# Moving the second residual add and the final layernorm scaling of each token tile from VectorE to GpSimd

A Trainium2 kernel in raw Bass, reviewed for correctness before it was run.

## The reference

~~~python
import numpy as np
import jax
import jax.numpy as jnp
def _softmax(x, axis=-1):
    return jax.nn.softmax(x, axis=axis)
def _gelu(x):
    return jax.nn.gelu(x, approximate=True)
def _silu(x):
    return jax.nn.silu(x)
def _sigmoid(x):
    return jax.nn.sigmoid(x)
def _layernorm(x, axis=-1, eps=1e-05):
    m = jnp.mean(x, axis=axis, keepdims=True)
    v = jnp.var(x, axis=axis, keepdims=True)
    return (x - m) / jnp.sqrt(v + eps)
def _scatter_add(tgt, idx, src, axis=0):
    return tgt.at[idx].add(src)
def _segment_sum(src, seg, n):
    return jax.ops.segment_sum(src, seg, n)
kernel_name = 'mk_seq_postln_d1_jaxref_r8_f908d2'
def setup_inputs(seed: int=0):
    np.random.seed(seed)
    _w = jnp.asarray
    def _L0_attn_setup():
        import jax, jax.numpy as jnp
        import numpy as np
        B, S, H, N, D = (2, 256, 128, 16, 64)
        PAD = -30000.0
        key = jax.random.key(seed)
        kx, kqkv, kout, krpe = jax.random.split(key, 4)
        x = jax.random.normal(kx, (B, S, H), jnp.float32)
        qkv = jax.random.normal(kqkv, (H, 3, N, D), jnp.float32) * H ** (-0.5)
        out_w = jax.random.normal(kout, (N, D, H), jnp.float32) * (N * D) ** (-0.5)
        rpe_bias = jax.random.normal(krpe, (N, S), jnp.float32) * 0.02
        return {'x': x, 'qkv': qkv, 'out_w': out_w, 'rpe_bias': rpe_bias}
    _L0_attn_in = _L0_attn_setup()
    def _L0_ffn_setup():
        import jax, jax.numpy as jnp
        import numpy as np
        DIM = 128
        def _reference_tuple_inner(x, W_r, W_k, W_v, mu_r, mu_k):
            B, T, C = x.shape
            x_prev = jnp.concatenate([jnp.zeros((B, 1, C), x.dtype), x[:, :-1, :]], axis=1)
            xr = mu_r * x + (1.0 - mu_r) * x_prev
            xk = mu_k * x + (1.0 - mu_k) * x_prev
            r = jax.nn.sigmoid(jnp.einsum('btc,dc->btd', xr, W_r))
            k = jnp.einsum('btc,dc->btd', xk, W_k)
            k_act = jnp.square(jax.nn.relu(k))
            out = r * jnp.einsum('btc,dc->btd', k_act, W_v)
            new_state = x[:, -1, :]
            return (out, new_state)
        key = jax.random.key(seed)
        ks = jax.random.split(key, 6)
        B, T, C = (8, 256, DIM)
        x = jax.random.normal(ks[0], (B, T, C), dtype=jnp.float32)
        s = 1.0 / np.sqrt(C)
        W_r = jax.random.uniform(ks[1], (C, C), jnp.float32, -s, s)
        W_k = jax.random.uniform(ks[2], (C, C), jnp.float32, -s, s)
        W_v = jax.random.uniform(ks[3], (C, C), jnp.float32, -s, s)
        mu_r = jax.random.uniform(ks[4], (C,), jnp.float32)
        mu_k = jax.random.uniform(ks[5], (C,), jnp.float32)
        return {'x': x, 'W_r': W_r, 'W_k': W_k, 'W_v': W_v, 'mu_r': mu_r, 'mu_k': mu_k}
    _L0_ffn_in = _L0_ffn_setup()
    _d = {'L0_attn_x': _L0_attn_in['x'], 'L0_attn_qkv': _L0_attn_in['qkv'], 'L0_attn_out_w': _L0_attn_in['out_w'], 'L0_attn_rpe_bias': _L0_attn_in['rpe_bias'], 'L0_ffn_W_r': _L0_ffn_in['W_r'], 'L0_ffn_W_k': _L0_ffn_in['W_k'], 'L0_ffn_W_v': _L0_ffn_in['W_v'], 'L0_ffn_mu_r': _L0_ffn_in['mu_r'], 'L0_ffn_mu_k': _L0_ffn_in['mu_k']}
    _x0 = _d['L0_attn_x']
    _d['L0_attn_x'] = jax.random.normal(jax.random.fold_in(jax.random.key(seed), 1), (4, 1024, 128), dtype=_x0.dtype)
    del _x0
    return _d
def reference(L0_attn_x, L0_attn_qkv, L0_attn_out_w, L0_attn_rpe_bias, L0_ffn_W_r, L0_ffn_W_k, L0_ffn_W_v, L0_ffn_mu_r, L0_ffn_mu_k):
    def _L0_attn_ref(x, qkv, out_w, rpe_bias):
        import jax, jax.numpy as jnp
        import numpy as np
        B, S, H, N, D = (2, 256, 128, 16, 64)
        PAD = -30000.0
        q, k, v = jnp.einsum('bsx,xMnd->Mbnsd', x, qkv)
        s = x.shape[1]
        a = jnp.einsum('bnsd,bntd->bnst', q, k) * q.shape[-1] ** (-0.5)
        cum = jnp.cumsum(rpe_bias[:, :s], axis=-1)
        rel = jnp.arange(s)[:, None] - jnp.arange(s)[None, :]
        bias = jnp.where(rel >= 0, cum[:, jnp.clip(rel, 0)], PAD)
        a = jax.nn.softmax(a + bias, axis=-1)
        mix = jnp.einsum('bnst,bntd->bnsd', a, v)
        return jnp.einsum('bnsd,ndx->bsx', mix, out_w)
    def _L0_ffn_ref(x, W_r, W_k, W_v, mu_r, mu_k):
        import jax, jax.numpy as jnp
        import numpy as np
        DIM = 128
        def _reference_tuple_inner(x, W_r, W_k, W_v, mu_r, mu_k):
            B, T, C = x.shape
            x_prev = jnp.concatenate([jnp.zeros((B, 1, C), x.dtype), x[:, :-1, :]], axis=1)
            xr = mu_r * x + (1.0 - mu_r) * x_prev
            xk = mu_k * x + (1.0 - mu_k) * x_prev
            r = jax.nn.sigmoid(jnp.einsum('btc,dc->btd', xr, W_r))
            k = jnp.einsum('btc,dc->btd', xk, W_k)
            k_act = jnp.square(jax.nn.relu(k))
            out = r * jnp.einsum('btc,dc->btd', k_act, W_v)
            new_state = x[:, -1, :]
            return (out, new_state)
        return _reference_tuple_inner(x, W_r, W_k, W_v, mu_r, mu_k)[0]
    x = L0_attn_x
    x = _layernorm(x + _L0_attn_ref(x, L0_attn_qkv, L0_attn_out_w, L0_attn_rpe_bias), axis=-1)
    x = _layernorm(x + _L0_ffn_ref(x, L0_ffn_W_r, L0_ffn_W_k, L0_ffn_W_v, L0_ffn_mu_r, L0_ffn_mu_k), axis=-1)
    return x
_drawn_inputs = setup_inputs
def setup_inputs(seed=0):
    import zlib
    import numpy as np
    out = dict(_drawn_inputs(seed))
    spreads = {}
    factors = {'L0_attn_rpe_bias': 6.542, 'L0_ffn_W_r': 3.161, 'L0_ffn_mu_r': 6.247}
    for name, (base, spread) in spreads.items():
        noise = np.random.default_rng([zlib.crc32(name.encode()), seed]).standard_normal(out[name].shape)
        drawn = base * np.exp(spread * noise) if base else spread * noise
        out[name] = jnp.asarray(drawn.astype(out[name].dtype))
    for name, factor in factors.items():
        out[name] = (out[name] * factor).astype(out[name].dtype)
    return out
~~~

## The kernel before

This version passed the check below.

Parts that the change does not touch are left out, as marked.

~~~python
import concourse.bass as bass
from concourse import mybir
from contextlib import ExitStack
F32 = mybir.dt.float32
F32R = mybir.dt.float32r
ALU = mybir.AluOpType
ACT = mybir.ActivationFunctionType
BATCH, SEQ, C = 4, 1024, 128
HEADS, D, SPAN = 16, 64, 256
P = 128
PAIRS = HEADS // 2
PAIR_STEPS = BATCH * PAIRS
TILES = SEQ // P
GROUP = 4
NEAR = SPAN + P
FAR = SEQ - NEAR
BANK = 512
SHORTEST = 256
MASKED = 30000.0
EPS = 1e-5
SCALE = -(D ** -0.5)
ROWS = [(h, i) for g in range(TILES // GROUP) for h in range(2) for i in range(GROUP * g, GROUP * g + GROUP)]
NROWS = len(ROWS)
LEAD = 4
PSLOTS = 8
def bank_list():
    out = []
    for r, (_, i) in enumerate(ROWS):
        for b0 in range(0, i + 1, 4):
            out.append((r, b0, min(4, i + 1 - b0)))
    return out
def score_at(r):
    if r < NROWS // 2:
        return BANK * (r % 4)
    width = P * (ROWS[r][1] + 1)
    return SEQ * (r % 2) + ((SEQ - width) // 2 if width - BANK < SHORTEST else 0)
def score_end(r):
    return score_at(r) + P * (ROWS[r][1] + 1 if ROWS[r][1] >= GROUP else GROUP)
def rows_since(r):
    return next(k for k in range(1, NROWS)
                if score_at((r - k) % NROWS) < score_end(r) and score_at(r) < score_end((r - k) % NROWS))
BANKS = bank_list()
NBANKS = len(BANKS)
EVACUATOR = "010110010100010101110111"
def evacuated(engine, k):
    return sum(int(c) == engine for c in EVACUATOR[:k + 1])
EVACUATED = [evacuated(engine, NBANKS) for engine in range(2)]
PROJ_SLOTS = (2, 3, 5, 7, 10, 15)
NPROJ = len(PROJ_SLOTS)
OUT_PROJ, LN1_RSTD, LN1 = 0, 1, 2
X1_T, SHIFT = 4, 4
X1_BANK = 4
LATE_SLOT = 8
RK_PROJ, GATE = 9, 11
V_PROJ, LN2_RSTD, LN2 = 12, 15, 15
TILE_MATMULS = (OUT_PROJ, RK_PROJ, V_PROJ)
WIDE = 4
MIX_FAR = (2, 5)
MIX_NEAR = 11
TILE_LAG = PAIRS + 1
CH = 13
INV_READY = (4, 13)
INV_BANK = (5, 21)
def build(nc, x, qkv, out_w, rpe, w_r, w_k, w_v, mu_r, mu_k, out):
    seq_d = nc.dram_tensor("bias_by_distance", (HEADS, 4 * P), F32, kind="Internal").ap()
    toeplitz = bass.AP(seq_d.tensor, 0, [[4 * P, HEADS], [1, P], [1, NEAR]])
    mix_d = nc.dram_tensor("mix_transposed", (PAIR_STEPS, P, SEQ), F32, kind="Internal").ap()
    inv_d = nc.dram_tensor("inverse_sums", (2, 2, 2 * GROUP, P), F32, kind="Internal").ap()
    xt_d = nc.dram_tensor("x_transposed", (BATCH, P, SEQ), F32, kind="Internal").ap()
    x_tiles = x.rearrange("b (t p) c -> p (b t) c", p=P)
    x_rows = x.rearrange("b s c -> (b s) c")
    out_rows = out.rearrange("b s c -> (b s) c")
    qkv_pairs = qkv.rearrange("c m (r h) d -> r c m (h d)", h=2)
    wo_pairs = out_w.rearrange("(r h) d c -> (h d) r c", h=2)
    with ExitStack() as ctx:
        def sb(name, shape, dt=F32):
            return ctx.enter_context(nc.sbuf_tensor(name, shape, dt))
        def ps(name, shape):
            return ctx.enter_context(nc.psum_tensor(name, shape, F32))
        def sem(name):
            return ctx.enter_context(nc.semaphore(name))
        ident = sb("ident", [P, P])
        wo = sb("wo", [P, PAIRS, C])
        w_t = sb("w_t", [P, 3, C])
        mu = sb("mu", [P, 4])
        eps = sb("eps", [P, 1])
        one = sb("one", [P, 1])
        x_cur = sb("x_cur", [P, SEQ])
        w_cur = [sb(f"w_cur{a}", [P, 3, P]) for a in range(2)]
        q_hi, q_lo, k_hi, k_lo = (sb(n, [P, SEQ], F32R) for n in ("q_hi", "q_lo", "k_hi", "k_lo"))
        v_pair = [sb(f"v_pair{a}", [P, TILES, P]) for a in range(2)]
        stacks = [sb(f"stacks{a}", [P, 6, SEQ], F32R) for a in range(2)]
        table = [sb(f"table{a}", [P, 2, SEQ]) for a in range(2)]
# ... lines 94 to 103 left out
        y1 = sb("y1", [P, C])
        o_tile = sb("o_tile", [P, C])
        x1 = sb("x1", [P, C])
        x1_t = sb("x1_t", [P, 1 + SEQ])
        shift = sb("shift", [P, 2, P])
        xr_t = sb("xr_t", [P, P])
        xk_t = sb("xk_t", [P, P])
        gate1, k_act, y2 = xr_t, xk_t, y1
        y3, gate = shift[:, 0, :], shift[:, 1, :]
        stats = sb("stats", [P, 2, 6])
# ... lines 114 to 203 left out
        def _(sp):
            sp.dma_start(rpe_in, rpe).then_inc(s_in_rpe, 16)
            sp.dma_start(x_in[:, 0:TILES, :], x_tiles[:, 0:TILES, :]).then_inc(s_in_x[0], 16)
            sp.dma_start(w_cur[0][:, :, :], qkv_pairs[0, :, :, :]).then_inc(s_w[0], 16)
            sp.dma_start(x_in[:, TILES:, :], x_tiles[:, TILES:, :]).then_inc(s_in_x[1], 16)
            def stack_q(n, h, done, cols=slice(0, SEQ)):
                own, dst = slice(D * h, D * h + D), q_st(h, n)
# ... lines 211 to 234 left out
            stack_k(0, 0, s_stack[0], second)
            sp.wait_ge(s_xt, BATCH - 1)
            for b in range(1, BATCH):
                sp.dma_start(xt_d[b, :, :], x_t[b - 1]).then_inc(s_xt_dram, 16)
# ... lines 239 to 241 left out
            def load_x_transposed(b):
                sp.wait_ge(s_proj, NPROJ * PAIRS * b)
                if b == 1:
                    sp.wait_ge(s_xt_dram, 16 * (BATCH - 1))
                sp.dma_start(x_cur[:, :], xt_d[b, :, :]).then_inc(s_x, 16)
            def store_mix(n, g):
# ... lines 248 to 260 left out
            def tile_loads(e):
                sp.wait_ge(s_chain, CH * e + 1)
                sp.dma_start(x_res[:, :], x_rows[e * P:e * P + P, :]).then_inc(s_xres, 16)
                for g in range(2):
                    sp.wait_ge(s_mix_d[g], 16 * PAIRS * (e // TILES + 1) + 16)
                tiles = mix_d.rearrange("(b r) d (t s) -> b t d r s", r=PAIRS, s=P)
                sp.dma_start(mix_tile[:, :, :], tiles[e // TILES, e % TILES, :, :, :]).then_inc(s_mixt, 16)
            def tile_store(e):
                sp.wait_ge(s_chain, CH * e + 2 * CH)
                sp.dma_start(out_rows[e * P:e * P + P, :], o_tile[:, :]).then_inc(s_store, 16)
            def load_mix_last(first, end):
                for g in range(2):
                    sp.wait_ge(s_mix_d[g], 16 * (PAIR_STEPS - PAIRS + end) + 16)
                for k in range(first, end):
                    sp.dma_start(mix_last[k], mix_d[PAIR_STEPS - PAIRS + k, :, :]).then_inc(last["mix_loaded"], 16)
            def step(n, prev, tile_too, more):
                if more and n > 0:
# ... lines 278 to 290 left out
                else:
                    sp.wait_ge(s_x, 16 * BATCH)
                    sp.wait_ge(s_proj, NPROJ * PAIR_STEPS)
                    sp.dma_start(x_last, x_tiles[:, TILES * (BATCH - 1):, :]).then_inc(last["x_loaded"], 16)
                    sp.wait_ge(s_biased, NROWS * n + 2)
                    load_mix_last(0, PAIRS - 2)
# ... lines 297 to 306 left out
                if not more:
                    load_mix_last(PAIRS - 2, PAIRS - 1)
                store_mix(n, 0) if more else None
                store_inverse(n, 1)
                if (n + 2) % PAIRS == 0 and n + 2 < PAIR_STEPS:
                    load_x_transposed((n + 2) // PAIRS)
                if tile_too:
                    tile_store(n - TILE_LAG)
            drive(step)
            spread_inverse(PAIR_STEPS - 1, 1)
            tile_store(PAIR_STEPS - TILE_LAG)
            for w in range(TILES // WIDE):
                sp.wait_ge(last["out"], w + 1)
                sp.dma_start(out.rearrange("b (t p) c -> b p t c", p=P)[BATCH - 1, :, WIDE * w:WIDE * (w + 1), :],
                             o_l[:, WIDE * P * w:WIDE * P * (w + 1)].rearrange("p (t c) -> p t c", c=C))\
                    .then_inc(last["stored"], 16)
            sp.wait_ge(last["stored"], 16 * TILES // WIDE)
            sp.wait_ge(s_store, 16 * (BATCH - 1) * TILES + 16)
        @block.gpsimd
        def _(pool):
            pool.memset(ident[:, :], 0.0).then_inc(s_const, 1)
            pool.wait_ge(s_const, 1)
            pool.affine_select(out=ident[:, :], in_=ident[:, :], compare_op=ALU.not_equal, fill=1.0, base=0,
                               pattern=[[-1, P]], channel_multiplier=1).then_inc(s_const, 1)
            pool.memset(above, 1.0).then_inc(s_const, 1)
            pool.wait_ge(s_const, 3)
            pool.affine_select(out=above, in_=above, compare_op=ALU.is_gt, fill=0.0, base=0,
                               pattern=[[P, 2], [-1, SPAN]], channel_multiplier=1).then_inc(s_const, 1)
            for a in range(2):
                pool.memset(table[a][:, :, NEAR:], 0.0).then_inc(s_zero, 1)
            pool.memset(x1_t[:, 0:1], 0.0).then_inc(s_zero, 1)
            pool.memset(eps[:, :], EPS).then_inc(s_zero, 1)
            pool.memset(one[:, :], 1.0).then_inc(s_zero, 1)
            for w in range(TILES // WIDE):
                cols = columns(w)
                pool.wait_ge(last["relu_k"], w + 1)
                nc.gpsimd.tensor_tensor(k_l[:, cols], k_l[:, cols], k_l[:, cols], ALU.mult)\
                    .then_inc(last["k_squared"], 1)
        @block.scalar
        def _(act):
            nc.scalar.preload_act_table_set("natural_log_exp_and_others")
            for a, w in enumerate((w_r, w_k, w_v)):
                act.dma_start(w_raw[:, a, :], w).then_inc(s_in_w, 16)
            act.dma_start(w_cur[1][:, :, :], qkv_pairs[1, :, :, :]).then_inc(s_w[1], 16)
            for a, m in enumerate((mu_r, mu_k)):
                act.dma_start(mu[:, a:a + 1], m.rearrange("(c a) -> c a", a=1)).then_inc(s_in_mu, 16)
            act.dma_start(wo[:, :, :], wo_pairs).then_inc(s_in_w, 16)
            def copy_x(b):
                act.wait_ge(s_setup_t, b + 2)
                nc.scalar.activation(x_t[b - 1], ps_s[0], ACT.Copy).then_inc(s_xt, 1)
            def project(m, c):
                if c == 0 and m > 0:
                    if m == 1:
                        act.wait_ge(s_first, 96)
                    for h in range(2):
                        act.wait_ge(s_stack[h], 96 * m)
                act.wait_ge(s_proj, NPROJ * m + c + 1)
                if c < 4:
                    which, at = chunk_of(m, c)
                    dst, scale = ((q_hi, SCALE), (k_hi, 1.0))[which]
                    half = slice(512 * at, 512 * at + 512)
                    nc.scalar.activation(dst[:, half], proj_bank(m, c), ACT.Copy, scale=scale).then_inc(s_hi, 1)
                else:
                    half = slice(4 * (c - 4), 4 * (c - 4) + 4)
                    if c == 4 and m >= 2:
                        act.wait_ge(s_pv, 2 * m)
                    nc.scalar.activation(v_pair[m % 2][:, half, :],
                                         proj_bank(m, c).rearrange("p (t d) -> p t d", d=P), ACT.Copy).then_inc(s_v, 1)
            def exps(n, r):
                width = P * (ROWS[r][1] + 1)
                act.wait_ge(s_biased, NROWS * n + r + 3)
                if n > 0 and r % (2 * GROUP) == 0:
# ... lines 379 to 382 left out
            def evacuate(n, k, tile_too):
# ... lines 384 to 387 left out
                if n == 0 and r == 3 * GROUP:
                    act.wait_ge(s_xt_dram, 16 * (BATCH - 1))
                act.wait_ge(s_tr, NBANKS * (n + 1) + k + 1)
                if k == X1_BANK and tile_too:
                    at = 1 + (n - TILE_LAG) % TILES * P
                    nc.scalar.activation(x1_t[:, at:at + P], ps_t[k % 2][:, P:2 * P], ACT.Copy).then_inc(s_x1t, 1)
                if k == INV_BANK[1]:
# ... lines 395 to 397 left out
                nc.scalar.activation(pt[h][g][:, b0:b0 + nb, P * (i % GROUP):P * (i % GROUP) + P],
                                     ps_t[k % 2][:, 0:nb * P].rearrange("p (b s) -> p b s", s=P),
                                     ACT.Copy).then_inc(s_ev[1], 1)
            def tile_step(n, slot):
                e = n - TILE_LAG
                for which, at in ((0, LN1_RSTD), (1, LN2_RSTD)):
                    if slot == at:
                        act.wait_ge(s_chain, CH * (e + 1) + (3 if which == 0 else 12))
                        nc.scalar.activation(lnv[:, which:which + 1], mv[:, which, 1:2], ACT.Ln,
                                             bias=eps[:, 0:1]).then_inc(s_ln, 1)
                        act.wait_ge(s_ln, 2 * e + which + 1)
                        nc.scalar.activation(rstd[:, which:which + 1], lnv[:, which:which + 1], ACT.Exp,
                                             scale=-0.5).then_inc(s_rstd, 1)
                if slot == RK_PROJ:
                    act.wait_ge(s_e6, e + 1)
                    nc.scalar.activation(gate, ps_m[:, 0:P], ACT.Exp, scale=-1.0)
                    nc.scalar.activation(k_act[:, :], ps_m[:, P:2 * P], ACT.Relu).then_inc(s_sig, 1)
            act.wait_ge(s_setup_t, 2)
            nc.scalar.activation(x_cur[:, SEQ // 2:], ps_s[0][:, SEQ // 2:], ACT.Copy).then_inc(s_x, 16)
# ... lines 417 to 442 left out
            def ln_rstd(which, w):
                tiles = slice(WIDE * w, WIDE * (w + 1))
                act.wait_ge(last[f"mv{which + 1}"], w + 1)
                nc.scalar.activation(lnv_l[:, which, tiles], mv_l[:, which, tiles, 1], ACT.Ln, bias=eps[:, 0:1])\
                    .then_inc(last[f"ln{which + 1}"], 1)
                act.wait_ge(last[f"ln{which + 1}"], w + 1)
                nc.scalar.activation(rstd_l[:, which, tiles], lnv_l[:, which, tiles], ACT.Exp, scale=-0.5)\
                    .then_inc(last[f"rstd{which + 1}"], 1)
            def copy_x1(w):
                cols = columns(w)
                act.wait_ge(s_chain, CH * ((BATCH - 1) * TILES) + 6)
                act.wait_ge(last["x1_transposed"], w + 1)
                nc.scalar.activation(x1_t[:, 1 + cols.start:1 + cols.stop], ps_s[1][:, cols], ACT.Copy)\
                    .then_inc(last["x1_t"], 1)
            def relu_and_gate(w):
                cols = columns(w)
                act.wait_ge(last["rk_projected"], w + 1)
                nc.scalar.activation(k_l[:, cols], ps_t[w][:, :], ACT.Relu).then_inc(last["relu_k"], 1)
                nc.scalar.activation(gate_l[:, cols], ps_s[0][:, cols], ACT.Abs).then_inc(last["gate"], 1)
                act.wait_ge(last["gate"], 4 * w + 1)
                nc.scalar.activation(gate_l[:, cols], gate_l[:, cols], ACT.Exp, scale=-1.0).then_inc(last["gate"], 1)
                act.wait_ge(last["gate"], 4 * w + 2)
                nc.scalar.activation(gate_l[:, cols], gate_l[:, cols], ACT.Ln, bias=one[:, 0:1])\
                    .then_inc(last["gate"], 1)
                act.wait_ge(last["log_gate"], w + 1)
                nc.scalar.activation(gate_l[:, cols], gate_l[:, cols], ACT.Exp).then_inc(last["gate"], 1)
            tile_step(PAIR_STEPS, LN1_RSTD)
            ln_rstd(0, 0)
            act.wait_ge(s_e4, 1)
            at = 1 + (TILES - 1) * P
            nc.scalar.activation(x1_t[:, at:at + P], ps_m[:, 0:P], ACT.Copy).then_inc(s_x1t, 1)
            copy_x1(0)
            ln_rstd(0, 1)
# ... lines 476 to 483 left out
        def _(dve):
# ... lines 485 to 500 left out
            def project(m, c):
# ... lines 502 to 505 left out
                nc.vector.scalar_tensor_tensor(out=lo[:, half], in0=proj_bank(m, c), scalar=scale,
                                               in1=hi[:, half].bitcast(F32), op0=ALU.mult, op1=ALU.subtract)\
                    .then_inc(s_lo, 1)
            def bias(n, r):
# ... lines 510 to 516 left out
                nc.vector.tensor_tensor_reduce(prob[:, r % PSLOTS, 0:width],
                                               ps_rows[:, score_at(r):score_at(r) + width],
                                               table[n % 2][:, h, 0:width][:, ::-1], 1.0, 3.0e38, ALU.add, ALU.min,
                                               low[:, r:r + 1]).then_inc(s_biased, 1)
            def invert(n, g):
                rows = slice(2 * GROUP * g, 2 * GROUP * (g + 1))
                dve.wait_ge(s_exp, NROWS * n + 2 * GROUP * (g + 1))
                if n > 0:
                    dve.wait_ge(s_tr, NBANKS * n + INV_BANK[g] + 1)
                nc.vector.reciprocal(inv[:, rows], total[:, rows]).then_inc(s_inv, 1)
            def evacuate(n, k):
                r, b0, nb = BANKS[k]
                h, i = ROWS[r]
                g = i // GROUP
                dve.wait_ge(s_pv, 2 * n + g + 1)
                if n == 0 and r == 3 * GROUP:
                    dve.wait_ge(s_xt_dram, 16 * (BATCH - 1))
                dve.wait_ge(s_tr, NBANKS * (n + 1) + k + 1)
                if k == INV_BANK[0]:
                    if n > 0:
                        dve.wait_ge(s_inv_d[0], 16 * n)
                    nc.vector.tensor_copy(inv_t[0][:, :], ps_t[k % 2][0:2 * GROUP, 3 * P:]).then_inc(s_inv_t[0], 1)
                nc.vector.tensor_copy(pt[h][g][:, b0:b0 + nb, P * (i % GROUP):P * (i % GROUP) + P],
                                      ps_t[k % 2][:, 0:nb * P].rearrange("p (b s) -> p b s", s=P)).then_inc(s_ev[0], 1)
            def store_mix(n, g):
                dve.wait_ge(s_pv, 2 * n + g + 3)
                dve.wait_ge(s_mix_d[g], 16 * n + 16)
                dve.wait_ge(s_inv_all[g], 32 * n + 32)
                nc.vector.tensor_tensor(mix_sb[g][:, :], ps_o[:, :], inv_all[g][:, :], ALU.mult).then_inc(s_o, 1)
            def tile_step(n, slot):
                e = n - TILE_LAG
                def link(ins, k):
                    ins.then_inc(s_chain, 1)
                    dve.wait_ge(s_chain, CH * (e + 1) + k)
                if slot == OUT_PROJ:
                    dve.wait_ge(s_e1, e + 1)
                    dve.wait_ge(s_xres, 16 * e + 16)
                    link(nc.vector.tensor_tensor(y1[:, :], ps_m[:, 0:C], x_res[:, :], ALU.add), 1)
                    link(nc.vector.bn_stats(stats[:, 0, :], y1[:, :]), 2)
                    nc.vector.bn_aggr(mv[:, 0, :], stats[:, 0, :]).then_inc(s_chain, 1)
                if slot == LN1:
                    dve.wait_ge(s_rstd, 2 * e + 1)
                    nc.vector.tensor_scalar(x1[:, :], y1[:, :], mv[:, 0, 0:1], rstd[:, 0:1],
                                            ALU.subtract, ALU.mult).then_inc(s_chain, 1)
                if slot == SHIFT:
                    dve.wait_ge(s_x1t, e + 1)
                    at = e % TILES * P
                    for a in range(2):
                        ins = nc.vector.tensor_scalar(shift[:, a, :], x1_t[:, at:at + P], mu[:, 2 + a:3 + a], None,
                                                      ALU.mult)
                    link(ins, 5)
                    for a, dst in enumerate((xr_t, xk_t)):
                        ins = nc.vector.scalar_tensor_tensor(out=dst[:, :], in0=x1_t[:, 1 + at:1 + at + P], scalar=mu[:, a:a + 1],
                                                             in1=shift[:, a, :], op0=ALU.mult, op1=ALU.add)
                    ins.then_inc(s_chain, 1)
                if slot == RK_PROJ:
                    dve.wait_ge(s_sig, e + 1)
                    nc.vector.tensor_tensor(k_act[:, :], k_act[:, :], k_act[:, :], ALU.mult)
                    nc.vector.tensor_scalar(gate1[:, :], gate, 1.0, None, ALU.add).then_inc(s_chain, 1)
                if slot == GATE:
                    dve.wait_ge(s_chain, CH * (e + 1) + 7)
                    nc.vector.reciprocal(gate, gate1[:, :]).then_inc(s_chain, 1)
                if slot == V_PROJ:
                    dve.wait_ge(s_e8, e + 1)
                    dve.wait_ge(s_chain, CH * (e + 1) + 8)
                    link(nc.vector.tensor_tensor(y2[:, :], ps_m[:, 0:C], gate, ALU.mult), 9)
                    link(nc.vector.tensor_tensor(y3, y2[:, :], x1[:, :], ALU.add), 10)
                    link(nc.vector.bn_stats(stats[:, 1, :], y3), 11)
                    nc.vector.bn_aggr(mv[:, 1, :], stats[:, 1, :]).then_inc(s_chain, 1)
                if slot == LN2:
                    dve.wait_ge(s_rstd, 2 * e + 2)
                    dve.wait_ge(s_store, 16 * e + 16)
                    nc.vector.tensor_scalar(o_tile[:, :], y3, mv[:, 1, 0:1], rstd[:, 1:2],
                                            ALU.subtract, ALU.mult).then_inc(s_chain, 1)
            for c in range(4):
                project(0, c)
            for r in range(LEAD):
                bias(0, r)
            dve.wait_ge(s_wt, 1)
            nc.vector.tensor_copy(w_t[:, :, :], ps_t[0][:, 0:3 * P].rearrange("p (a n) -> p a n", a=3)).then_inc(s_wt, 1)
            dve.wait_ge(s_in_mu, 32)
            nc.vector.tensor_scalar(mu[:, 2:4], mu[:, 0:2], -1.0, 1.0, ALU.mult, ALU.add).then_inc(s_mu, 1)
            def empty_banks(n, slot):
                for k in range(NBANKS):
                    if BANKS[k][0] == slot and EVACUATOR[k] == "0":
                        evacuate(n, k)
            def step(n, prev, tile_too, more):
                for slot in range(NROWS):
                    if slot == LATE_SLOT:
                        empty_banks(n, slot)
                    for row in rows_ahead(n, more, slot):
                        bias(*row)
                    if tile_too and slot == GATE:
                        tile_step(n, slot)
                    if slot in INV_READY:
                        invert(n, INV_READY.index(slot))
                    if more and slot in PROJ_SLOTS[:4]:
                        project(n + 1, PROJ_SLOTS.index(slot))
                    if slot != LATE_SLOT:
                        empty_banks(n, slot)
                    if prev and slot == MIX_FAR[1] + 1:
                        store_mix(n - 1, 1)
                    if slot == MIX_NEAR + 1:
                        store_mix(n, 0)
                    if tile_too and slot != GATE:
                        tile_step(n, slot)
            drive(step)
            def add_residual(w):
                cols = columns(w)
                dve.wait_ge(s_tr, NBANKS * (PAIR_STEPS + 1))
                dve.wait_ge(last["x_loaded"], 16)
                dve.wait_ge(last["out_projected"], w + 1)
                nc.vector.tensor_tensor(y1_l[:, cols], ps_s[0][:, cols], x_cur[:, cols], ALU.add)\
                    .then_inc(last["part1"], 1)
            def each(w):
                return range(WIDE * w, WIDE * (w + 1))
            def norm_stats(which, w, y):
                for t in each(w):
# ... lines 635 to 637 left out
                for t in each(w):
                    ins = nc.vector.bn_aggr(mv_l[:, which, t, :], stats_l[:, which, t, :])
                ins.then_inc(last[f"mv{which + 1}"], 1)
            def normed(which, w, y, dst, done):
                dve.wait_ge(last[f"rstd{which + 1}"], w + 1)
                for t in each(w):
                    ins = nc.vector.tensor_scalar(dst[:, P * t:P * t + P], y[:, P * t:P * t + P],
# ... lines 645 to 647 left out
            def add_last_pair(w):
                cols = columns(w)
                dve.wait_ge(last["pair_projected"], w + 1)
                dve.wait_ge(last["part1"], w + 1)
                nc.vector.tensor_tensor(y1_l[:, cols], ps_s[1][:, cols], y1_l[:, cols], ALU.add)\
                    .then_inc(last["y1"], 1)
                dve.wait_ge(last["y1"], w + 1)
                norm_stats(0, w, y1_l)
            def shift_tokens(w):
                cols = columns(w)
                dve.wait_ge(last["x1_t"], w + 1)
                for a, dst in enumerate((shr_l, shk_l)):
                    ins = nc.vector.tensor_scalar(dst[:, cols], x1_t[:, cols], mu[:, 2 + a:3 + a], None, ALU.mult)
                ins.then_inc(last["shifted"], 1)
                dve.wait_ge(last["shifted"], w + 1)
                for a, (dst, shifted) in enumerate(((xr_l, shr_l), (xk_l, shk_l))):
                    ins = nc.vector.scalar_tensor_tensor(out=dst[:, cols], in0=x1_t[:, 1 + cols.start:1 + cols.stop],
                                                         scalar=mu[:, a:a + 1], in1=shifted[:, cols],
                                                         op0=ALU.mult, op1=ALU.add)
                ins.then_inc(last["xrk"], 1)
            def log_gate(w):
                cols = columns(w)
                dve.wait_ge(last["gate"], 4 * w + 3)
                nc.vector.scalar_tensor_tensor(out=gate_l[:, cols], in0=ps_s[0][:, cols], scalar=0.0,
                                               in1=gate_l[:, cols], op0=ALU.min, op1=ALU.subtract)\
                    .then_inc(last["log_gate"], 1)
            def gated_sum(w):
                cols = columns(w)
                dve.wait_ge(last["v_projected"], w + 1)
                dve.wait_ge(last["gate"], 4 * w + 4)
                nc.vector.tensor_tensor(y1_l[:, cols], ps_s[1][:, cols], gate_l[:, cols], ALU.mult)\
                    .then_inc(last["y2"], 1)
                dve.wait_ge(last["y2"], w + 1)
                nc.vector.tensor_tensor(y3_l[:, cols], y1_l[:, cols], x1_l[:, cols], ALU.add)\
                    .then_inc(last["y3"], 1)
                dve.wait_ge(last["y3"], w + 1)
                norm_stats(1, w, y3_l)
            for slot in sorted({OUT_PROJ, LN1}):
                tile_step(PAIR_STEPS, slot)
            add_residual(0)
            add_last_pair(0)
            normed(0, 0, y1_l, x1_l, last["x1"])
            store_mix(PAIR_STEPS - 1, 1)
            tile_step(PAIR_STEPS, SHIFT)
            shift_tokens(0)
            add_residual(1)
            add_last_pair(1)
            normed(0, 1, y1_l, x1_l, last["x1"])
            for slot in sorted({RK_PROJ, GATE}):
                tile_step(PAIR_STEPS, slot)
            shift_tokens(1)
            log_gate(0)
            tile_step(PAIR_STEPS, V_PROJ)
            gated_sum(0)
            tile_step(PAIR_STEPS, LN2)
            log_gate(1)
            normed(1, 0, y3_l, o_l, last["out"])
            gated_sum(1)
            normed(1, 1, y3_l, o_l, last["out"])
        @block.tensor
        def _(pe):
            pe.wait_ge(s_const, 2)
            pe.wait_ge(s_in_rpe, 16)
            for a in range(2):
                ins = nc.tensor.transpose(ps_t[0][:, HEADS * a:HEADS * a + HEADS],
                                          pt[0][0][0:HEADS, 0, P * a:P * a + P], ident[0:HEADS, 0:HEADS])
            ins.then_inc(s_rpe_t, 1)
            def transpose_x(b, first=0, end=TILES):
                pe.wait_ge(s_in_x[min(b, 1)], 16)
                if b == 1:
                    pe.wait_ge(s_x_first, 1)
                    pe.wait_ge(s_x, 16)
                if b > 1:
                    pe.wait_ge(s_xt, b - 1)
                for t in range(first, end):
                    ins = nc.tensor.transpose(ps_s[0][:, P * t:P * t + P], x_in[:, TILES * b + t, :], ident[:, :])
                ins.then_inc(s_setup_t, 1)
            transpose_x(0, 0, GROUP)
            transpose_x(0, GROUP, TILES)
            pe.wait_ge(s_rpe_t, 2)
            pe.wait_ge(s_const, 4)
            for a in range(2):
                ins = nc.tensor.matmul(ps_t[1][0:HEADS, 0:SPAN], rpe_t[:, a, :], above[:, a, :],
                                       start=(a == 0), stop=(a == 1))
            ins.then_inc(s_seq_mm, 1)
            def wait_chunk(m, c):
                if 0 <= c < 4:
                    pe.wait_ge(s_lo, 4 * m + c + 1)
                else:
                    pe.wait_ge(s_v, 2 * m + (c - 3 if c > 0 else 0))
            def wait_tile(e, matmuls):
                if matmuls in (0, 1):
                    pe.wait_ge(s_chain, CH * (e + matmuls) + (9 if matmuls == 0 else 1))
                elif matmuls == 2:
                    pe.wait_ge(s_sig, e + 1)
                else:
                    pe.wait_ge(s_chain, CH * (e + 1) + 9)
            def project(m, c, tile_too):
                if c == 0:
# ... lines 747 to 787 left out
            def transpose(n, r, tile_too):
                pe.wait_ge(s_exp, NROWS * n + r + 1)
                for k in (k for k in range(NBANKS) if BANKS[k][0] == r):
# ... lines 791 to 802 left out
                    if k == X1_BANK and tile_too:
                        pe.wait_ge(s_chain, CH * (n - TILE_LAG + 1) + 4)
                        ins = nc.tensor.transpose(ps_t[k % 2][:, P:2 * P], x1[:, :], ident[:, :])
                    ins.then_inc(s_tr, 1)
            def mix(n, g, first, end):
# ... lines 808 to 814 left out
                for j in range(first, end):
# ... lines 816 to 819 left out
                    if j == final:
                        ins.then_inc(s_pv, 1)
            def tile_step(n, slot, more=False):
                e = n - TILE_LAG
                if more and slot in TILE_MATMULS:
                    wait_chunk(n + 1, sum(at <= slot for at in PROJ_SLOTS) - 1)
                if n == PAIR_STEPS - 1 and slot == OUT_PROJ:
                    pe.wait_ge(s_v, 2 * PAIR_STEPS)
                if slot in TILE_MATMULS:
                    wait_tile(e, TILE_MATMULS.index(slot))
# ... lines 830 to 835 left out
                if slot == RK_PROJ:
                    pe.wait_ge(s_chain, CH * (e + 1) + 6)
                    nc.tensor.matmul(ps_m[:, 0:P], xr_t[:, :], w_t[:, 0, :], start=True, stop=True)
                    nc.tensor.matmul(ps_m[:, P:2 * P], w_t[:, 1, :], xk_t[:, :], start=True, stop=True)\
                        .then_inc(s_e6, 1)
                if slot == V_PROJ:
                    pe.wait_ge(s_chain, CH * (e + 1) + 7)
                    nc.tensor.matmul(ps_m[:, 0:C], k_act[:, :], w_t[:, 2, :], start=True, stop=True).then_inc(s_e8, 1)
            pe.sem_inc(s_tr, NBANKS)
            pe.sem_inc(s_pv, 2)
# ... lines 846 to 851 left out
            transpose_x(3)
            pe.wait_ge(s_xt, BATCH - 1)
            pe.wait_ge(s_lo, 4)
            for r in range(LEAD):
# ... lines 856 to 884 left out
            def project_last_pair(w):
                pe.wait_ge(s_o, 2 * (PAIR_STEPS - 1) + w + 2)
                for t in range(WIDE):
                    ins = nc.tensor.matmul(ps_s[1][:, P * (WIDE * w + t):P * (WIDE * w + t) + P],
                                           mix_sb[w][:, P * t:P * t + P], wo[:, PAIRS - 1, :], start=True, stop=True)
                ins.then_inc(last["pair_projected"], 1)
            def transpose_x1(w):
                pe.wait_ge(last["x1"], w + 1)
                for t in range(WIDE * w, WIDE * (w + 1)):
                    ins = nc.tensor.transpose(ps_s[1][:, P * t:P * t + P], x1_l[:, P * t:P * t + P], ident[:, :])
                ins.then_inc(last["x1_transposed"], 1)
            def project_rk(w):
                if w == 0:
                    for which in range(2):
                        pe.wait_ge(s_ev[which], EVACUATED[which] * (PAIR_STEPS + 1))
                pe.wait_ge(last["xrk"], w + 1)
                for t in range(WIDE * w, WIDE * (w + 1)):
# ... lines 902 to 912 left out
            pe.wait_ge(last["mix_loaded"], 16 * (PAIRS - 1))
            pe.wait_ge(s_biased, NROWS * PAIR_STEPS + 2)
            out_project(0)
            project_last_pair(0)
            mix(PAIR_STEPS - 1, 1, 0, TILES)
            wait_tile((BATCH - 1) * TILES - 1, 1)
            pe.wait_ge(s_chain, CH * (BATCH - 1) * TILES + 4)
            nc.tensor.transpose(ps_m[:, 0:P], x1[:, :], ident[:, :]).then_inc(s_e4, 1)
            transpose_x1(0)
            out_project(1)
            project_last_pair(1)
            pe.wait_ge(s_x1t, (BATCH - 1) * TILES)
            tile_step(PAIR_STEPS, RK_PROJ)
            project_rk(0)
# ... lines 927 to 931 left out
_INS = ['L0_attn_x', 'L0_attn_qkv', 'L0_attn_out_w', 'L0_attn_rpe_bias', 'L0_ffn_W_r', 'L0_ffn_W_k', 'L0_ffn_W_v',
        'L0_ffn_mu_r', 'L0_ffn_mu_k']
def kernel(**inputs):
# ... lines 935 to 940 left out
    for name in _INS:
        a = _np.ascontiguousarray(inputs[name])
        arrays[f"in_{name}"] = a
        args.append(nc.dram_tensor(f"in_{name}", a.shape, _mybir.dt.from_np(a.dtype), kind="ExternalInput").ap())
    shape = inputs['L0_attn_x'].shape
    args.append(nc.dram_tensor("out_y", shape, _mybir.dt.float32, kind="ExternalOutput").ap())
# ... lines 947 to 950 left out
~~~

## The change

VectorE carries most of the per-tile work, while GpSimd is idle from setup until the two squaring steps of the final batch. The change gives GpSimd two links of each tile's 13-link chain: `y3 = y2 + x1`, and the final subtract-and-scale into `o_tile`. VectorE keeps the gated product and the layernorm statistics, which move to their own slot `LN2_STATS`. `s_chain` still numbers the links, and the tail interleaves the last tile's finish with the two squaring steps of the final batch.

~~~diff
--- before.py
+++ after.py
@@ -51,9 +51,9 @@
 X1_T, SHIFT = 4, 4
 X1_BANK = 4
 LATE_SLOT = 8
 RK_PROJ, GATE = 9, 11
-V_PROJ, LN2_RSTD, LN2 = 12, 15, 15
+V_PROJ, LN2_STATS, LN2_RSTD = 12, 13, 15
 TILE_MATMULS = (OUT_PROJ, RK_PROJ, V_PROJ)
 WIDE = 4
 MIX_FAR = (2, 5)
 MIX_NEAR = 11
@@ -336,13 +336,26 @@
                 pool.memset(table[a][:, :, NEAR:], 0.0).then_inc(s_zero, 1)
             pool.memset(x1_t[:, 0:1], 0.0).then_inc(s_zero, 1)
             pool.memset(eps[:, :], EPS).then_inc(s_zero, 1)
             pool.memset(one[:, :], 1.0).then_inc(s_zero, 1)
-            for w in range(TILES // WIDE):
+            def finish_tile(e):
+                pool.wait_ge(s_chain, CH * (e + 1) + 9)
+                nc.gpsimd.tensor_tensor(y3, y2[:, :], x1[:, :], ALU.add).then_inc(s_chain, 1)
+                pool.wait_ge(s_chain, CH * (e + 1) + 12)
+                pool.wait_ge(s_rstd, 2 * e + 2)
+                pool.wait_ge(s_store, 16 * e + 16)
+                nc.gpsimd.tensor_scalar(o_tile[:, :], y3, mv[:, 1, 0:1], rstd[:, 1:2],
+                                        ALU.subtract, ALU.mult).then_inc(s_chain, 1)
+            def square(w):
                 cols = columns(w)
                 pool.wait_ge(last["relu_k"], w + 1)
                 nc.gpsimd.tensor_tensor(k_l[:, cols], k_l[:, cols], k_l[:, cols], ALU.mult)\
                     .then_inc(last["k_squared"], 1)
+            for e in range((BATCH - 1) * TILES - 1):
+                finish_tile(e)
+            square(0)
+            finish_tile((BATCH - 1) * TILES - 1)
+            square(1)
         @block.scalar
         def _(act):
             nc.scalar.preload_act_table_set("natural_log_exp_and_others")
             for a, w in enumerate((w_r, w_k, w_v)):
@@ -550,8 +563,9 @@
                     dve.wait_ge(s_chain, CH * (e + 1) + k)
                 if slot == OUT_PROJ:
                     dve.wait_ge(s_e1, e + 1)
                     dve.wait_ge(s_xres, 16 * e + 16)
+                    dve.wait_ge(s_chain, CH * (e + 1))
                     link(nc.vector.tensor_tensor(y1[:, :], ps_m[:, 0:C], x_res[:, :], ALU.add), 1)
                     link(nc.vector.bn_stats(stats[:, 0, :], y1[:, :]), 2)
                     nc.vector.bn_aggr(mv[:, 0, :], stats[:, 0, :]).then_inc(s_chain, 1)
                 if slot == LN1:
@@ -578,17 +592,13 @@
                     nc.vector.reciprocal(gate, gate1[:, :]).then_inc(s_chain, 1)
                 if slot == V_PROJ:
                     dve.wait_ge(s_e8, e + 1)
                     dve.wait_ge(s_chain, CH * (e + 1) + 8)
-                    link(nc.vector.tensor_tensor(y2[:, :], ps_m[:, 0:C], gate, ALU.mult), 9)
-                    link(nc.vector.tensor_tensor(y3, y2[:, :], x1[:, :], ALU.add), 10)
+                    nc.vector.tensor_tensor(y2[:, :], ps_m[:, 0:C], gate, ALU.mult).then_inc(s_chain, 1)
+                if slot == LN2_STATS:
+                    dve.wait_ge(s_chain, CH * (e + 1) + 10)
                     link(nc.vector.bn_stats(stats[:, 1, :], y3), 11)
                     nc.vector.bn_aggr(mv[:, 1, :], stats[:, 1, :]).then_inc(s_chain, 1)
-                if slot == LN2:
-                    dve.wait_ge(s_rstd, 2 * e + 2)
-                    dve.wait_ge(s_store, 16 * e + 16)
-                    nc.vector.tensor_scalar(o_tile[:, :], y3, mv[:, 1, 0:1], rstd[:, 1:2],
-                                            ALU.subtract, ALU.mult).then_inc(s_chain, 1)
             for c in range(4):
                 project(0, c)
             for r in range(LEAD):
                 bias(0, r)
@@ -698,9 +708,9 @@
             shift_tokens(1)
             log_gate(0)
             tile_step(PAIR_STEPS, V_PROJ)
             gated_sum(0)
-            tile_step(PAIR_STEPS, LN2)
+            tile_step(PAIR_STEPS, LN2_STATS)
             log_gate(1)
             normed(1, 0, y3_l, o_l, last["out"])
             gated_sum(1)
             normed(1, 1, y3_l, o_l, last["out"])
~~~

## The check

The check is the build for the chip, then a run in the instruction-level simulator with its race detector on. The run must end, and the outputs must be finite and agree with the reference within bounds. The ways it can end:

A. it passes
B. a data race: two accesses to the same memory (SBUF, PSUM or DRAM) that nothing orders, a PSUM bank conflict among them
C. a semaphore race: a wait that different increments can meet, or an increment or clear that is not ordered with a wait and can change what the wait sees
D. deadlock or hang: instructions wait on each other for ever, whether the build finds the cycle, the simulator stops, or the run times out
E. NaN or inf turns up in an output or on the way
F. wrong values: finite, but they differ from the reference by more than the check allows
G. a read of memory that was never written or still holds another tile's data, or an access out of bounds
H. the build refuses the kernel: no space, an operand or instruction that the hardware rules do not allow, or a check of the builder such as low-precision accumulation
I. the chip stops the program with an error

## The review, before the run

**Chain count.** The existing waits (`CH * e + 2 * CH` in `tile_store`, `CH * (e + 1) + k` in `link`) imply that `s_chain` starts at 13. Each tile must then add exactly 13.
- VectorE now adds links 1–9, 11 and 12, and GpSimd adds 10 and 13. The sum is unchanged, and the last tile ends at 13·25 = 325, as `tile_store(23)` needs.

**Order of increments from two engines.** This place deserves the least trust, since `s_chain` now rises from both VectorE and GpSimd.
- 9→10: GpSimd waits `CH * (e + 1) + 9`.
- 10→11: VectorE waits `CH * (e + 1) + 10`. `link` then waits for 11 before `bn_aggr` adds 12.
- 12→13: GpSimd waits for 12.
- 13→1 of the next tile: the added `dve.wait_ge(s_chain, CH * (e + 1))` closes it. Without this wait, VectorE could count link 1 before GpSimd counted 13.
- Links 3→4 go through `s_rstd`, 4→5 through `s_x1t`, and 6→7 through `s_sig`, all as before.

The increments are totally ordered, so each threshold names one set of events.

**Buffers.**
- `y2` is `y1`: GpSimd reads it at link 10. The next write is the next tile's link 1, after 13.
- `x1`: read at 10 and rewritten at the next `LN1`, after that same wait.
- `y3` is `shift[:, 0, :]`: its earlier reader is link 6. GpSimd's read at 13 precedes the next `SHIFT`.
- `gate` is the other half of `shift`. VectorE reads it at link 9, and ACT rewrites it only after link 6 of the next tile.
- `mv[:, 1, :]`: written at 12 and read at 13. The next write comes a tile later.
- `rstd[:, 1:2]`: guarded by `s_rstd >= 2 * e + 2`. ACT rewrites it only after the next tile's link 12.
- `o_tile`: `s_store >= 16 * e + 16` means store e−1 has landed. Store e waits for link 13.
- `ps_m`: still last read at link 9, which PE waits for. GpSimd touches no PSUM.

**Ordering lost from VectorE.** The old `LN2` made VectorE wait for `s_rstd` and `s_store` at slot 15.
- That now happens through GpSimd at slot 0 of the next step, after that slot's bias and bank evacuations.
- Those ran without any such wait in steps 0–8, where there is no tile, so they cannot depend on it.

**Deadlock in the loop.**
- At slot 13 VectorE needs only GpSimd's add. GpSimd has already finished tile e−1, because slot 0 waited for that.
- ACT's slot-15 wait for link 12 now also lies behind `invert(n, 1)`, which needs all 16 exps of the step.
- ACT must finish those exps before evacuating bank 21 of row 14, because that bank carries the transposed inverses. ACT's order is not fully shown, but evacuation by row puts this before slot 15.
- The new slot-0 wait is later than the old slot-15 wait on the same ACT work.

**Tail.**
- The loop on GpSimd finishes tiles 0–22. Then come `square(0)`, tile 23 and `square(1)`, so both `k_squared` increments remain.
- VectorE runs `log_gate(0)`, `V_PROJ`, `gated_sum(0)`, `LN2_STATS`. `gated_sum(0)` needs `square(0)`, which precedes tile 23 on GpSimd.
- The old VectorE order forces ACT to run tile 23's `LN2_RSTD` after `relu_and_gate(0)` and before `relu_and_gate(1)`. `square(1)` therefore waits for nothing behind itself.
- `tile_store(23)` follows link 13.

**Operands and numerics.** All new GpSimd operands are fp32 in SBUF on 128 partitions, with [P, 1] fp32 scalars. The arithmetic and its order are unchanged. The Trainium skill's GPSIMD reference warns of stale reads across Q7 cores; these ops stay within their partitions, and the y3 read also waits on semaphores. Sharing an SBUF port with VectorE costs time only.

**Names.** Every shown use of `LN2` is replaced. `LN2_STATS` = 13 clashes with no other VectorE tile slot.

Chances: A 87%, B 3%, C 3%, D 3%, E 0.5%, F 1%, G 0.5%, H 1.5%, I 0.5%.

Forecast: A

## The result

The version passed the check. It also gave the right result on a Trainium2 chip.

## An earlier try

An earlier version of this change failed with a semaphore race:

~~~text
SemaphoreRace: DVE (I-5953) increments semaphore 154:tile_chain from 26 to 27 and is not ordered after SP (I-450)'s wait for it >= 26, which can be met by Pool (I-1424) (incremented it to 26) and also by this update: on hardware the wait may pass after either.
~~~

From that version to this one:

~~~diff
--- before.py
+++ after.py
@@ -331,31 +331,36 @@
             pool.memset(above, 1.0).then_inc(s_const, 1)
             pool.wait_ge(s_const, 3)
             pool.affine_select(out=above, in_=above, compare_op=ALU.is_gt, fill=0.0, base=0,
                                pattern=[[P, 2], [-1, SPAN]], channel_multiplier=1).then_inc(s_const, 1)
             for a in range(2):
                 pool.memset(table[a][:, :, NEAR:], 0.0).then_inc(s_zero, 1)
             pool.memset(x1_t[:, 0:1], 0.0).then_inc(s_zero, 1)
             pool.memset(eps[:, :], EPS).then_inc(s_zero, 1)
             pool.memset(one[:, :], 1.0).then_inc(s_zero, 1)
-            for e in range((BATCH - 1) * TILES):
+            def finish_tile(e):
                 pool.wait_ge(s_chain, CH * (e + 1) + 9)
                 nc.gpsimd.tensor_tensor(y3, y2[:, :], x1[:, :], ALU.add).then_inc(s_chain, 1)
                 pool.wait_ge(s_chain, CH * (e + 1) + 12)
                 pool.wait_ge(s_rstd, 2 * e + 2)
                 pool.wait_ge(s_store, 16 * e + 16)
                 nc.gpsimd.tensor_scalar(o_tile[:, :], y3, mv[:, 1, 0:1], rstd[:, 1:2],
                                         ALU.subtract, ALU.mult).then_inc(s_chain, 1)
-            for w in range(TILES // WIDE):
+            def square(w):
                 cols = columns(w)
                 pool.wait_ge(last["relu_k"], w + 1)
                 nc.gpsimd.tensor_tensor(k_l[:, cols], k_l[:, cols], k_l[:, cols], ALU.mult)\
                     .then_inc(last["k_squared"], 1)
+            for e in range((BATCH - 1) * TILES - 1):
+                finish_tile(e)
+            square(0)
+            finish_tile((BATCH - 1) * TILES - 1)
+            square(1)
         @block.scalar
         def _(act):
             nc.scalar.preload_act_table_set("natural_log_exp_and_others")
             for a, w in enumerate((w_r, w_k, w_v)):
                 act.dma_start(w_raw[:, a, :], w).then_inc(s_in_w, 16)
             act.dma_start(w_cur[1][:, :, :], qkv_pairs[1, :, :, :]).then_inc(s_w[1], 16)
             for a, m in enumerate((mu_r, mu_k)):
                 act.dma_start(mu[:, a:a + 1], m.rearrange("(c a) -> c a", a=1)).then_inc(s_in_mu, 16)
             act.dma_start(wo[:, :, :], wo_pairs).then_inc(s_in_w, 16)
@@ -553,18 +558,19 @@
                 nc.vector.tensor_tensor(mix_sb[g][:, :], ps_o[:, :], inv_all[g][:, :], ALU.mult).then_inc(s_o, 1)
             def tile_step(n, slot):
                 e = n - TILE_LAG
                 def link(ins, k):
                     ins.then_inc(s_chain, 1)
                     dve.wait_ge(s_chain, CH * (e + 1) + k)
                 if slot == OUT_PROJ:
                     dve.wait_ge(s_e1, e + 1)
                     dve.wait_ge(s_xres, 16 * e + 16)
+                    dve.wait_ge(s_chain, CH * (e + 1))
                     link(nc.vector.tensor_tensor(y1[:, :], ps_m[:, 0:C], x_res[:, :], ALU.add), 1)
                     link(nc.vector.bn_stats(stats[:, 0, :], y1[:, :]), 2)
                     nc.vector.bn_aggr(mv[:, 0, :], stats[:, 0, :]).then_inc(s_chain, 1)
                 if slot == LN1:
                     dve.wait_ge(s_rstd, 2 * e + 1)
                     nc.vector.tensor_scalar(x1[:, :], y1[:, :], mv[:, 0, 0:1], rstd[:, 0:1],
                                             ALU.subtract, ALU.mult).then_inc(s_chain, 1)
                 if slot == SHIFT:
                     dve.wait_ge(s_x1t, e + 1)
~~~

## Which parts matter

Each of these was run through the same check:

- the change without its part at lines 554 to 554 (from `link(nc.vector.tensor_tensor(y1[:, :], ps_m[:, 0:C], x_res[:, :], ALU.`) of the kernel before: failed with a semaphore race ("SemaphoreRace: DVE (I-5953) increments semaphore 154:tile_chain from 26 to 27 and is not ordered after SP (I-450)'s wait for it >= 26, which can be met by Pool (I-1424) (incremented it to 26) and also by this update: on hardware the wait may pass after either.")

## Why

**What the change needs.** `s_chain` counts 13 links per tile, and engines wait for thresholds in that count. VectorE used to add all of them. Now GpSimd adds links 10 and 13, so every hand-over between the two engines needs a wait. The existing thresholds imply a start of 13.

**Tile to next tile: decided by two runs.** Tile 0 takes the count from 13 to 26, and GpSimd's `o_tile` write is the increment to 26. Tile 1's link 1 on VectorE takes it from 26 to 27. `tile_store(0)` on SP waits for `CH * e + 2 * CH`, which is 26; `tile_loads` waits for 13e + 1, which is never 26.

If VectorE could add link 1 while GpSimd was still on link 13, the count would reach 26 through VectorE. SP could then store `o_tile` before it was written. The tool says this of the semaphore: VectorE's update "is not ordered after SP (I-450)'s wait for it >= 26, which can be met by Pool (I-1424) (incremented it to 26) and also by this update".

The line that closes it is `dve.wait_ge(s_chain, CH * (e + 1))`, which is 26 for e = 1. It stands before the instruction that counts link 1. The earlier try lacked it and failed. The full change without only this line failed with the same message and instruction numbers. The wait is therefore necessary, and the new GpSimd order does not replace it.

The `link` on that instruction already waited for `CH * (e + 1) + 1`, or 27, but only after its own increment. That wait needs GpSimd's link 13 too, so it holds back VectorE's later writes to `y3`. It cannot stop SP from passing early.

**Inside a tile.** GpSimd waits for 9 before link 10. VectorE waits for `CH * (e + 1) + 10` before `bn_stats`. GpSimd waits for 12 before link 13. Each wait stands ahead of the instruction that adds the next count, so no other threshold can be met by the wrong engine. Dropping any one of these was not run.

**Buffers.** GpSimd reads `y2` (the same memory as `y1`) and `x1` at link 10, and the next tile rewrites both after 13. `y3` is half of `shift`, which the next `SHIFT` rewrites, also after 13. `o_tile` is protected by `pool.wait_ge(s_store, 16 * e + 16)`, with the store itself waiting for link 13.

**The tail.** The second repair moves `square(0)` ahead of the last `finish_tile`. On VectorE, `gated_sum(0)` stands before `tile_step(PAIR_STEPS, LN2_STATS)`, which adds links 11 and 12 of tile 23. `gated_sum(0)` waits for `v_projected`, and that projection consumes `k_l`, which `square(0)` prepares.

In the earlier order, GpSimd ran all 24 tile finishes before any squaring. Tile 23's finish would wait for link 12, which stands behind `gated_sum(0)` on VectorE. That in turn would wait through TensorE for a squaring still behind the finish on GpSimd. This reads as a deadlock, but no run shows it: the earlier try failed with the race between tiles 0 and 1. TensorE's projection from `k_l` and its wait on `k_squared` are in lines left out, so that step is inferred.

**Not settled.** Whether the tail order alone is necessary is reasoned only. ScalarE's order of the last `LN2_RSTD` against its second `relu_and_gate` is left out; the passing run shows that it works.

## On a chip

The version gave the right result on a Trainium2 chip, so the result of that run is not in question; a simulator pass alone does not show the cost of sharing SBUF ports. The Trainium skill's page "SBUF — State Buffer" says that a VectorE instruction with two SBUF inputs contends with a GpSimd instruction that reads SBUF, so a moved instruction on GpSimd, which reads SBUF, and such a VectorE instruction may block one another; no timing is shown.

## The review in hindsight

The forecast was right. The deciding step was the hand-over between tiles: "13→1 of the next tile: the added `dve.wait_ge(s_chain, CH * (e + 1))` closes it. Without this wait, VectorE could count link 1 before GpSimd counted 13." The run without that line failed at this place.

The review did not name the waiter that would be hit. Comparing the thresholds in the code shown points to it: among them only `tile_store`, at `CH * e + 2 * CH`, waits on the last link of a tile while the next tile's first link could supply the count.

It also noted that `gated_sum(0)` needs `square(0)`, which precedes tile 23 on GpSimd. No run tests that step alone.

## What to carry to other kernels

When part of a chain that one engine counted on a semaphore moves to a second engine, check every hand-over, including the last link of one trip to the first link of the next, because program order no longer orders those increments. The wait must stand before the instruction that adds the next count; a wait after that increment does not stop a third engine's wait from being met by the wrong update. List the waits at each hand-over value to find who would pass early: here it was the output store.
